# First full raw-semaphore kernel: embedding gather, bilinear pair interaction in split float32r, and the three-layer top MLP

A Trainium2 kernel in raw Bass, reviewed for correctness before it was run.

## The reference

~~~python
import numpy as np
import jax
import jax.numpy as jnp
def _softmax(x, axis=-1):
    return jax.nn.softmax(x, axis=axis)
def _gelu(x):
    return jax.nn.gelu(x, approximate=True)
def _silu(x):
    return jax.nn.silu(x)
def _sigmoid(x):
    return jax.nn.sigmoid(x)
def _layernorm(x, axis=-1, eps=1e-05):
    m = jnp.mean(x, axis=axis, keepdims=True)
    v = jnp.var(x, axis=axis, keepdims=True)
    return (x - m) / jnp.sqrt(v + eps)
def _scatter_add(tgt, idx, src, axis=0):
    return tgt.at[idx].add(src)
def _segment_sum(src, seg, n):
    return jax.ops.segment_sum(src, seg, n)
kernel_name = 'mk_dlrm_tower_d1_rec_r8_343027'
def setup_inputs(seed: int=0):
    np.random.seed(seed)
    _w = jnp.asarray
    def _rec_inputs():
        import jax
        import jax.numpy as jnp
        _tk = jax.random.key(seed)
        dense_ctx = jax.random.normal(jax.random.fold_in(_tk, 190), (2048, 16), jnp.float32)
        ids = jnp.stack([jax.random.randint(jax.random.fold_in(_tk, 200 + f), (2048,), 0, v, jnp.int32) for f, v in enumerate([1000, 1000, 1000, 1250, 1250, 1250, 1250, 1000, 12500, 125000, 1250, 1250, 1000, 1000, 12500, 125000, 1250, 125000, 1250, 12500, 1250, 12500, 12500, 1250, 1000, 1250, 1000, 1250, 1250, 12500, 1250, 1250])], axis=1)
        tbl_0 = 0.05 * jax.random.normal(jax.random.fold_in(_tk, 500 + 0), (1000, 64), jnp.float32)
        tbl_1 = 0.05 * jax.random.normal(jax.random.fold_in(_tk, 500 + 1), (1000, 64), jnp.float32)
        tbl_2 = 0.05 * jax.random.normal(jax.random.fold_in(_tk, 500 + 2), (1000, 64), jnp.float32)
        tbl_3 = 0.05 * jax.random.normal(jax.random.fold_in(_tk, 500 + 3), (1250, 64), jnp.float32)
        tbl_4 = 0.05 * jax.random.normal(jax.random.fold_in(_tk, 500 + 4), (1250, 64), jnp.float32)
        tbl_5 = 0.05 * jax.random.normal(jax.random.fold_in(_tk, 500 + 5), (1250, 64), jnp.float32)
        tbl_6 = 0.05 * jax.random.normal(jax.random.fold_in(_tk, 500 + 6), (1250, 64), jnp.float32)
        tbl_7 = 0.05 * jax.random.normal(jax.random.fold_in(_tk, 500 + 7), (1000, 64), jnp.float32)
        tbl_8 = 0.05 * jax.random.normal(jax.random.fold_in(_tk, 500 + 8), (12500, 64), jnp.float32)
        tbl_9 = 0.05 * jax.random.normal(jax.random.fold_in(_tk, 500 + 9), (125000, 64), jnp.float32)
        tbl_10 = 0.05 * jax.random.normal(jax.random.fold_in(_tk, 500 + 10), (1250, 64), jnp.float32)
        tbl_11 = 0.05 * jax.random.normal(jax.random.fold_in(_tk, 500 + 11), (1250, 64), jnp.float32)
        tbl_12 = 0.05 * jax.random.normal(jax.random.fold_in(_tk, 500 + 12), (1000, 64), jnp.float32)
        tbl_13 = 0.05 * jax.random.normal(jax.random.fold_in(_tk, 500 + 13), (1000, 64), jnp.float32)
        tbl_14 = 0.05 * jax.random.normal(jax.random.fold_in(_tk, 500 + 14), (12500, 64), jnp.float32)
        tbl_15 = 0.05 * jax.random.normal(jax.random.fold_in(_tk, 500 + 15), (125000, 64), jnp.float32)
        tbl_16 = 0.05 * jax.random.normal(jax.random.fold_in(_tk, 500 + 16), (1250, 64), jnp.float32)
        tbl_17 = 0.05 * jax.random.normal(jax.random.fold_in(_tk, 500 + 17), (125000, 64), jnp.float32)
        tbl_18 = 0.05 * jax.random.normal(jax.random.fold_in(_tk, 500 + 18), (1250, 64), jnp.float32)
        tbl_19 = 0.05 * jax.random.normal(jax.random.fold_in(_tk, 500 + 19), (12500, 64), jnp.float32)
        tbl_20 = 0.05 * jax.random.normal(jax.random.fold_in(_tk, 500 + 20), (1250, 64), jnp.float32)
        tbl_21 = 0.05 * jax.random.normal(jax.random.fold_in(_tk, 500 + 21), (12500, 64), jnp.float32)
        tbl_22 = 0.05 * jax.random.normal(jax.random.fold_in(_tk, 500 + 22), (12500, 64), jnp.float32)
        tbl_23 = 0.05 * jax.random.normal(jax.random.fold_in(_tk, 500 + 23), (1250, 64), jnp.float32)
        tbl_24 = 0.05 * jax.random.normal(jax.random.fold_in(_tk, 500 + 24), (1000, 64), jnp.float32)
        tbl_25 = 0.05 * jax.random.normal(jax.random.fold_in(_tk, 500 + 25), (1250, 64), jnp.float32)
        tbl_26 = 0.05 * jax.random.normal(jax.random.fold_in(_tk, 500 + 26), (1000, 64), jnp.float32)
        tbl_27 = 0.05 * jax.random.normal(jax.random.fold_in(_tk, 500 + 27), (1250, 64), jnp.float32)
        tbl_28 = 0.05 * jax.random.normal(jax.random.fold_in(_tk, 500 + 28), (1250, 64), jnp.float32)
        tbl_29 = 0.05 * jax.random.normal(jax.random.fold_in(_tk, 500 + 29), (12500, 64), jnp.float32)
        tbl_30 = 0.05 * jax.random.normal(jax.random.fold_in(_tk, 500 + 30), (1250, 64), jnp.float32)
        tbl_31 = 0.05 * jax.random.normal(jax.random.fold_in(_tk, 500 + 31), (1250, 64), jnp.float32)
        _rk = jax.random.fold_in(_tk, 7)
        W_top1 = 0.0441942 * jax.random.normal(jax.random.fold_in(_tk, 801), (512, 512), jnp.float32)
        W_top2 = 0.0441942 * jax.random.normal(jax.random.fold_in(_tk, 802), (512, 256), jnp.float32)
        W_top3 = 0.0625 * jax.random.normal(jax.random.fold_in(_tk, 803), (256, 1), jnp.float32)
        b_top1 = jnp.zeros((512,), jnp.float32)
        b_top2 = jnp.zeros((256,), jnp.float32)
        return (dense_ctx, ids, tbl_0, tbl_1, tbl_2, tbl_3, tbl_4, tbl_5, tbl_6, tbl_7, tbl_8, tbl_9, tbl_10, tbl_11, tbl_12, tbl_13, tbl_14, tbl_15, tbl_16, tbl_17, tbl_18, tbl_19, tbl_20, tbl_21, tbl_22, tbl_23, tbl_24, tbl_25, tbl_26, tbl_27, tbl_28, tbl_29, tbl_30, tbl_31, W_top1, b_top1, W_top2, b_top2, W_top3)
    dense_ctx, ids, tbl_0, tbl_1, tbl_2, tbl_3, tbl_4, tbl_5, tbl_6, tbl_7, tbl_8, tbl_9, tbl_10, tbl_11, tbl_12, tbl_13, tbl_14, tbl_15, tbl_16, tbl_17, tbl_18, tbl_19, tbl_20, tbl_21, tbl_22, tbl_23, tbl_24, tbl_25, tbl_26, tbl_27, tbl_28, tbl_29, tbl_30, tbl_31, W_top1, b_top1, W_top2, b_top2, W_top3 = _rec_inputs()
    def _L0_rec_setup():
        import jax, jax.numpy as jnp
        import numpy as np
        BATCH = 1024
        NUM_FIELDS = 32
        EMBED_DIM = 64
        NUM_IX = NUM_FIELDS * (NUM_FIELDS - 1) // 2
        key = jax.random.key(seed)
        kx, kk = jax.random.split(key)
        x = jax.random.normal(kx, (BATCH, NUM_FIELDS, EMBED_DIM), dtype=jnp.float32)
        fan = EMBED_DIM + EMBED_DIM
        limit = float(np.sqrt(6.0 / fan))
        kernel = jax.random.uniform(kk, (EMBED_DIM, NUM_IX, EMBED_DIM), dtype=jnp.float32, minval=-limit, maxval=limit)
        return {'x': x, 'kernel': kernel}
    _L0_rec_all = _L0_rec_setup()
    _L0_rec_in = {k: v for k, v in _L0_rec_all.items() if k in ('kernel',)}
    del _L0_rec_all
    return {'dense_ctx': dense_ctx, 'ids': ids, 'tbl_0': tbl_0, 'tbl_1': tbl_1, 'tbl_2': tbl_2, 'tbl_3': tbl_3, 'tbl_4': tbl_4, 'tbl_5': tbl_5, 'tbl_6': tbl_6, 'tbl_7': tbl_7, 'tbl_8': tbl_8, 'tbl_9': tbl_9, 'tbl_10': tbl_10, 'tbl_11': tbl_11, 'tbl_12': tbl_12, 'tbl_13': tbl_13, 'tbl_14': tbl_14, 'tbl_15': tbl_15, 'tbl_16': tbl_16, 'tbl_17': tbl_17, 'tbl_18': tbl_18, 'tbl_19': tbl_19, 'tbl_20': tbl_20, 'tbl_21': tbl_21, 'tbl_22': tbl_22, 'tbl_23': tbl_23, 'tbl_24': tbl_24, 'tbl_25': tbl_25, 'tbl_26': tbl_26, 'tbl_27': tbl_27, 'tbl_28': tbl_28, 'tbl_29': tbl_29, 'tbl_30': tbl_30, 'tbl_31': tbl_31, 'W_top1': W_top1, 'b_top1': b_top1, 'W_top2': W_top2, 'b_top2': b_top2, 'W_top3': W_top3, 'L0_rec_kernel': _L0_rec_in['kernel']}
def reference(dense_ctx, ids, tbl_0, tbl_1, tbl_2, tbl_3, tbl_4, tbl_5, tbl_6, tbl_7, tbl_8, tbl_9, tbl_10, tbl_11, tbl_12, tbl_13, tbl_14, tbl_15, tbl_16, tbl_17, tbl_18, tbl_19, tbl_20, tbl_21, tbl_22, tbl_23, tbl_24, tbl_25, tbl_26, tbl_27, tbl_28, tbl_29, tbl_30, tbl_31, W_top1, b_top1, W_top2, b_top2, W_top3, L0_rec_kernel):
    import jax
    import jax.numpy as jnp
    def _L0_rec_ref(x, kernel):
        import jax, jax.numpy as jnp
        import numpy as np
        BATCH = 1024
        NUM_FIELDS = 32
        EMBED_DIM = 64
        NUM_IX = NUM_FIELDS * (NUM_FIELDS - 1) // 2
        num_fields = x.shape[1]
        row, col = np.triu_indices(num_fields, k=1)
        p = x[:, row]
        q = x[:, col]
        out = jnp.einsum('bni,oni,bno->bn', p, kernel, q)
        return out
    e = jnp.stack([tbl_0[ids[:, 0]], tbl_1[ids[:, 1]], tbl_2[ids[:, 2]], tbl_3[ids[:, 3]], tbl_4[ids[:, 4]], tbl_5[ids[:, 5]], tbl_6[ids[:, 6]], tbl_7[ids[:, 7]], tbl_8[ids[:, 8]], tbl_9[ids[:, 9]], tbl_10[ids[:, 10]], tbl_11[ids[:, 11]], tbl_12[ids[:, 12]], tbl_13[ids[:, 13]], tbl_14[ids[:, 14]], tbl_15[ids[:, 15]], tbl_16[ids[:, 16]], tbl_17[ids[:, 17]], tbl_18[ids[:, 18]], tbl_19[ids[:, 19]], tbl_20[ids[:, 20]], tbl_21[ids[:, 21]], tbl_22[ids[:, 22]], tbl_23[ids[:, 23]], tbl_24[ids[:, 24]], tbl_25[ids[:, 25]], tbl_26[ids[:, 26]], tbl_27[ids[:, 27]], tbl_28[ids[:, 28]], tbl_29[ids[:, 29]], tbl_30[ids[:, 30]], tbl_31[ids[:, 31]]], axis=1)
    z = _L0_rec_ref(e, L0_rec_kernel)
    z = z.reshape(z.shape[0], -1)
    h = jnp.concatenate([z, dense_ctx], axis=1)
    h = jnp.maximum(h @ W_top1 + b_top1, 0.0)
    h = jnp.maximum(h @ W_top2 + b_top2, 0.0)
    y = h @ W_top3
    return y
_drawn_inputs = setup_inputs
def setup_inputs(seed=0):
    import zlib
    import numpy as np
    out = dict(_drawn_inputs(seed))
    spreads = {'b_top1': (0.0, 0.1), 'b_top2': (0.0, 0.1)}
    factors = {}
    for name, (base, spread) in spreads.items():
        noise = np.random.default_rng([zlib.crc32(name.encode()), seed]).standard_normal(out[name].shape)
        drawn = base * np.exp(spread * noise) if base else spread * noise
        out[name] = jnp.asarray(drawn.astype(out[name].dtype))
    for name, factor in factors.items():
        out[name] = (out[name] * factor).astype(out[name].dtype)
    return out
~~~

## The kernel

A first version; none has passed the check yet.

The kernel gathers 32 embedding fields per 512-row chunk and transposes each field with a duplicate copy. It contracts each field with the pair kernels using high and low float32r halves, to keep near-fp32 accuracy in two matmul passes. Products with the partner fields are reduced by a sliding 0/1 selector matmul into rows of z, which go to a DRAM scratch. The MLP buffers reuse the front of the split kernel's SBUF space, and their loads start during the last chunk so that the MLP can follow at once.

~~~python
import numpy as np
import concourse.bass as bass
import concourse.mybir as mybir
from contextlib import ExitStack
F32 = mybir.dt.float32
F32R = mybir.dt.float32r
I32 = mybir.dt.int32
ALU = mybir.AluOpType
ACT = mybir.ActivationFunctionType
P = 128
B, FIELDS, D = 2048, 32, 64
DENSE = 16
H1, H2 = 512, 256
CHUNK = 512
CHUNKS = B // CHUNK
TILES = CHUNK // P
IDS_HALF = FIELDS // 2
GROUPS = [(j, k) for j in range(1, FIELDS) for k in range((j + 1) // 2)]
NG = len(GROUPS)
PAIRS = NG // 2
QUADS = NG // 4
BLOCKS = 2 * NG // P
QUADS_PER_BLOCK = QUADS // BLOCKS
FIRST = {j: GROUPS.index((j, 0)) for j in range(1, FIELDS)}
LAST = {j: FIRST[j] + (j + 1) // 2 - 1 for j in range(1, FIELDS)}
K_BLOCK = 1024
K_BLOCKS = NG * P // K_BLOCK
LANDING = 8
PRODUCT_SLOTS = 4
def transpose_before_pair(f):
    return 0 if f <= 2 else FIRST[f - 1] // 2 + 1
def z_row(q):
    return P * (q // 64) + 32 * (q % 4) + 2 * (q % 64 // 4)
def build(nc, ids, dense_t, tables, kern, w1, b1, w2, b2, w3, out):
    z_dram = nc.dram_tensor("z_scratch", [CHUNKS, BLOCKS, P, CHUNK], F32, kind="Internal").ap()
    ctx = ExitStack()
    with ctx:
        def sem(name):
            return ctx.enter_context(nc.semaphore(name))
        def sb(name, shape, dt=F32, on=ctx):
            return on.enter_context(nc.sbuf_tensor(name, shape, dt))
        selector = sb("selector", [P, 62])
        identity = sb("identity", [P, P])
        b1_sb = sb("b1_sb", [P, H1 // P])
        b2_sb = sb("b2_sb", [P, H2 // P])
        w3_sb = sb("w3_sb", [P, H2 // P])
        ids_sb = [sb(f"ids_sb{h}", [P, TILES, IDS_HALF], I32) for h in range(2)]
        pair_phase = ExitStack()
        k_split = sb("k_split", [P, NG * P], F32R, pair_phase)
        xt = sb("xt", [P, FIELDS // 2, CHUNK], F32, pair_phase)
        x_hi = sb("x_hi", [P, 2, CHUNK], F32R, pair_phase)
        x_lo = sb("x_lo", [P, 2, CHUNK], F32R, pair_phase)
        landing = sb("landing", [P, LANDING, TILES, D], F32, pair_phase)
        product = sb("product", [P, PRODUCT_SLOTS, 2, CHUNK], F32, pair_phase)
        k_raw = product[:, 0:2].rearrange("p a b n -> p a (b n)")
        doubled = sb("doubled", [P, 2, TILES, 2, D], F32, pair_phase)
        z_stage = sb("z_stage", [P, CHUNK], F32, pair_phase)
        pair_phase.close()
        mlp_phase = ExitStack()
        w1_sb = sb("w1_sb", [P, H1 // P, H1], F32, mlp_phase)
        w2_sb = sb("w2_sb", [P, H1 // P, H2], F32, mlp_phase)
        z_sb = sb("z_sb", [P, CHUNKS, BLOCKS, CHUNK], F32, mlp_phase)
        h1_sb = sb("h1_sb", [P, 2, H1 // P, CHUNK], F32, mlp_phase)
        h2_sb = sb("h2_sb", [P, CHUNKS, H2 // P, CHUNK], F32, mlp_phase)
        y_sb = sb("y_sb", [P, CHUNK], F32, mlp_phase)
        mlp_phase.close()
        mlp_bytes = 4 * (4 * H1 + 4 * H2 + CHUNKS * BLOCKS * CHUNK + 2 * 4 * CHUNK + CHUNKS * 2 * CHUNK + CHUNK)
        mlp_free_pair = -(-mlp_bytes // (4 * P)) // 2 + 1
        t_ps = ctx.enter_context(nc.psum_tensor("t_ps", [P, 2, 2, CHUNK], F32))
        x_ps = ctx.enter_context(nc.psum_tensor("x_ps", [P, 2, CHUNK], F32))
        z_ps = ctx.enter_context(nc.psum_tensor("z_ps", [P, 2, CHUNK], F32))
        ids_loaded = [sem(f"ids_loaded{h}") for h in range(2)]
        gathered = [sem(f"gathered{s}") for s in range(LANDING)]
        doubles_made = sem("doubles_made")
        transposed = sem("transposed")
        hi_made = sem("hi_made")
        lo_made = sem("lo_made")
        xt_copied = sem("xt_copied")
        t_done = sem("t_done")
        products_done = sem("products_done")
        summed = sem("summed")
        z_copied = sem("z_copied")
        z_stored = sem("z_stored")
        k_loaded = [sem(f"k_loaded{s}") for s in range(2)]
        k_rounded = sem("k_rounded")
        k_split_done = sem("k_split_done")
        zeroed = sem("zeroed")
        constants = sem("constants")
        small_loaded = sem("small_loaded")
        w_loaded = sem("w_loaded")
        z_loaded = [sem(f"z_loaded{c}") for c in range(CHUNKS)]
        dense_loaded = [sem(f"dense_loaded{c}") for c in range(CHUNKS)]
        l1_done = sem("l1_done")
        h1_made = sem("h1_made")
        l2_done = sem("l2_done")
        h2_made = sem("h2_made")
        l3_done = sem("l3_done")
        y_made = sem("y_made")
        y_stored = sem("y_stored")
        block = ctx.enter_context(nc.Block())
        @block.sync
        def _(sp):
            def load_ids(c, h):
                rows = ids[bass.ds(c * CHUNK, CHUNK), h * IDS_HALF:(h + 1) * IDS_HALF]
                sp.dma_start(ids_sb[h][:], rows.rearrange("(t p) f -> p t f", p=P)).then_inc(ids_loaded[h], 16)
            load_ids(0, 0)
            load_ids(0, 1)
            for n in range(K_BLOCKS):
                if n >= 2:
                    sp.wait_ge(k_split_done, n - 1)
                for half in range(2):
                    sp.dma_start(k_raw[half * D:(half + 1) * D, n % 2, :],
                                 kern[:, n * K_BLOCK:(n + 1) * K_BLOCK]).then_inc(k_loaded[n % 2], 16)
            sp.dma_start(b1_sb[:], b1.rearrange("(p m) -> p m", p=P)).then_inc(small_loaded, 16)
            sp.dma_start(b2_sb[:], b2.rearrange("(p m) -> p m", p=P)).then_inc(small_loaded, 16)
            sp.dma_start(w3_sb[:], w3.rearrange("(p m) -> p m", p=P)).then_inc(small_loaded, 16)
            def chunk(c, more):
                for b in range(BLOCKS):
                    sp.wait_ge(z_copied, (c + 1) * BLOCKS + b + 1)
                    sp.dma_start(z_dram[bass.ds(c, 1), b].rearrange("a p n -> (a p) n"), z_stage[:])\
                      .then_inc(z_stored, 16)
                    if more and b == 0:
                        sp.wait_ge(transposed, (c + 1) * FIELDS + IDS_HALF)
                        load_ids(c + 1, 0)
                if more:
                    sp.wait_ge(transposed, (c + 2) * FIELDS)
                    load_ids(c + 1, 1)
            with sp.Fori(0, CHUNKS - 1) as c:
                chunk(c, True)
            sp.wait_ge(t_done, CHUNKS * PAIRS + mlp_free_pair)
            sp.dma_start(w1_sb[:], w1.rearrange("(k p) n -> p k n", p=P)).then_inc(w_loaded, 16)
            sp.dma_start(w2_sb[:], w2.rearrange("(k p) n -> p k n", p=P)).then_inc(w_loaded, 16)
            def load_z(c):
                sp.wait_ge(z_stored, 16 * BLOCKS * (c + 1))
                sp.dma_start(z_sb[:, c], z_dram[c].rearrange("b p n -> p b n")).then_inc(z_loaded[c], 16)
            def load_dense(c):
                sp.wait_ge(z_loaded[c], 16)
                for m in range(DENSE):
                    row = z_row(LAST[2 * m + 1]) + 1
                    sp.dma_start(z_sb[row % P:row % P + 1, c, row // P, :],
                                 dense_t[m:m + 1, c * CHUNK:(c + 1) * CHUNK]).then_inc(dense_loaded[c], 16)
            for c in range(CHUNKS - 1):
                load_z(c)
            for c in range(CHUNKS - 1):
                load_dense(c)
            chunk(CHUNKS - 1, False)
            load_z(CHUNKS - 1)
            load_dense(CHUNKS - 1)
            sp.wait_ge(y_made, CHUNKS)
            sp.dma_start(out.rearrange("(c n) o -> c (n o)", c=CHUNKS), y_sb[0:97:32, :]).then_inc(y_stored, 16)
            sp.wait_ge(y_stored, 16)
        @block.gpsimd
        def _(pool):
            pool.memset(identity[:], 0.0).then_inc(zeroed, 1)
            pool.wait_ge(zeroed, 1)
            pool.affine_select(out=identity[:], in_=identity[:], compare_op=ALU.not_equal, fill=1.0, base=0,
                               pattern=[[-1, P]], channel_multiplier=1).then_inc(constants, 1)
            with pool.Fori(0, CHUNKS) as c:
                for f in range(FIELDS):
                    h, col = f // IDS_HALF, f % IDS_HALF
                    if col == 0:
                        pool.wait_ge(ids_loaded[h], (c + 1) * 16)
                    pool.wait_ge(doubles_made, (c + 1) * FIELDS + f - LANDING + 1)
                    for t in range(TILES):
                        pool.indirect_dma_start(
                            out=landing[:, f % LANDING, t, :], out_offset=None, in_=tables[f][:, :],
                            in_offset=bass.IndirectOffsetOnAxis(ap=ids_sb[h][:, t, col:col + 1], axis=0),
                        ).then_inc(gathered[f % LANDING], 16)
        @block.tensor
        def _(pe):
            pe.sem_inc(transposed, FIELDS)
            pe.sem_inc(t_done, PAIRS)
            pe.sem_inc(summed, QUADS)
            pe.wait_ge(constants, 3)
            def transpose_field(c, f):
                pe.wait_ge(doubles_made, (c + 1) * FIELDS + f + 1)
                pe.wait_ge(xt_copied, (c + 1) * FIELDS + f - 1)
                pe.wait_ge(lo_made, (c + 1) * (FIELDS - 1) + (f - 2 if f >= 2 else f - 1))
                for t in range(TILES):
                    last = pe.transpose(x_ps[:, f % 2, t * P:(t + 1) * P],
                                        doubled[:, f % 2, t].rearrange("p a d -> p (a d)"), identity[:])
                last.then_inc(transposed, 1)
            def contract_pair(c, p):
                pe.wait_ge(products_done, (c + 1) * PAIRS + p - 1)
                for g in range(2):
                    q = 2 * p + g
                    j, k = GROUPS[q]
                    if k == 0:
                        pe.wait_ge(lo_made, (c + 1) * (FIELDS - 1) + j)
                    if q % (K_BLOCK // P) == 0:
                        pe.wait_ge(k_split_done, q // (K_BLOCK // P) + 1)
                    w = k_split[:, q * P:(q + 1) * P]
                    pe.matmul(t_ps[:, p % 2, g, :], w, x_hi[:, j % 2, :], start=True, stop=False)
                    last = pe.matmul(t_ps[:, p % 2, g, :], w, x_lo[:, j % 2, :], start=False, stop=True)
                last.then_inc(t_done, 1)
            def sum_quad(c, Q):
                b, r = Q // QUADS_PER_BLOCK, Q % QUADS_PER_BLOCK
                if r == 0:
                    pe.wait_ge(z_copied, (c + 1) * BLOCKS + b - 1)
                pe.wait_ge(products_done, (c + 1) * PAIRS + 2 * Q + 2)
                for s in range(4):
                    last = pe.matmul(z_ps[32 * s:32 * s + 32, b % 2, :], selector[:, 30 - 2 * r:62 - 2 * r],
                                     product[:, (2 * Q + s // 2) % PRODUCT_SLOTS, s % 2, :],
                                     start=(r == 0), stop=(r == QUADS_PER_BLOCK - 1), skip_group_check=True)
                last.then_inc(summed, 1)
            with pe.Fori(0, CHUNKS) as c:
                for p in range(PAIRS):
                    for f in range(FIELDS):
                        if transpose_before_pair(f) == p:
                            transpose_field(c, f)
                    contract_pair(c, p)
                    if p % 2 and p > 1:
                        sum_quad(c, p // 2 - 1)
                sum_quad(c, QUADS - 1)
            pe.wait_ge(w_loaded, 32)
            pe.wait_ge(small_loaded, 48)
            def layer1(c):
                pe.wait_ge(z_loaded[c], 16)
                pe.wait_ge(dense_loaded[c], 16 * DENSE)
                for m in range(H1 // P):
                    if c:
                        pe.wait_ge(h1_made, (c - 1) * 4 + m + 1)
                    for k in range(BLOCKS):
                        last = pe.matmul(t_ps[:, m // 2, m % 2, :], w1_sb[:, k, m * P:(m + 1) * P],
                                         z_sb[:, c, k, :], start=(k == 0), stop=(k == BLOCKS - 1))
                    last.then_inc(l1_done, 1)
            def layer2(c):
                pe.wait_ge(h1_made, (c + 1) * 4)
                for m in range(H2 // P):
                    if c:
                        pe.wait_ge(h2_made, (c - 1) * 2 + m + 1)
                    for k in range(H1 // P):
                        last = pe.matmul(x_ps[:, m, :], w2_sb[:, k, m * P:(m + 1) * P],
                                         h1_sb[:, c % 2, k, :], start=(k == 0), stop=(k == H1 // P - 1))
                    last.then_inc(l2_done, 1)
            layer1(0)
            for c in range(CHUNKS):
                if c + 1 < CHUNKS:
                    layer1(c + 1)
                layer2(c)
            pe.wait_ge(h2_made, CHUNKS * 2)
            pe.wait_ge(z_copied, (CHUNKS + 1) * BLOCKS)
            for k in range(H2 // P):
                for c in range(CHUNKS):
                    last = pe.matmul(z_ps[32 * c:32 * c + 1, 0, :], w3_sb[:, k:k + 1], h2_sb[:, c, k, :],
                                     start=(k == 0), stop=(k == H2 // P - 1), skip_group_check=True)
            last.then_inc(l3_done, 1)
        @block.scalar
        def _(act):
            act.sem_inc(doubles_made, FIELDS)
            act.sem_inc(xt_copied, FIELDS)
            act.sem_inc(z_copied, BLOCKS)
            for n in range(K_BLOCKS):
                act.wait_ge(k_loaded[n % 2], 32 * (n // 2 + 1))
                act.activation(k_split[:, n * K_BLOCK:(n + 1) * K_BLOCK], k_raw[:, n % 2, :], ACT.Copy)\
                   .then_inc(k_rounded, 1)
            def double_field(c, f):
                act.wait_ge(gathered[f % LANDING], (c * (FIELDS // LANDING) + f // LANDING + 1) * 16 * TILES)
                act.wait_ge(transposed, (c + 1) * FIELDS + f - 1)
                rows = landing[:, f % LANDING].rearrange("p t (a d) -> p t a d", a=1).to_broadcast((P, TILES, 2, D))
                act.activation(doubled[:, f % 2], rows, ACT.Copy).then_inc(doubles_made, 1)
            def take_field(c, f):
                half = slice(D * (f % 2), D * (f % 2) + D)
                act.wait_ge(transposed, (c + 1) * FIELDS + f + 1)
                if f:
                    if f >= 3:
                        act.wait_ge(t_done, (c + 1) * PAIRS + LAST[f - 2] // 2 + 1)
                    else:
                        act.wait_ge(t_done, c * PAIRS + LAST[f + FIELDS - 2 if f == 1 else FIELDS - 2] // 2 + 1)
                    act.activation(x_hi[:, f % 2, :], x_ps[:, f % 2, :], ACT.Copy).then_inc(hi_made, 1)
                act.wait_ge(products_done, c * PAIRS + (FIRST[FIELDS - 1] + f // 2) // 2 + 1)
                act.activation(xt[half, f // 2, :], x_ps[half, f % 2, :], ACT.Copy).then_inc(xt_copied, 1)
            def take_block(c, b):
                act.wait_ge(summed, (c + 1) * QUADS + (b + 1) * QUADS_PER_BLOCK)
                if b:
                    act.wait_ge(z_stored, (c * BLOCKS + b) * 16)
                else:
                    act.wait_ge(z_stored, c * BLOCKS * 16)
                act.activation(z_stage[:], z_ps[:, b % 2, :], ACT.Copy).then_inc(z_copied, 1)
            with act.Fori(0, CHUNKS) as c:
                double_field(c, 0)
                double_field(c, 1)
                for p in range(PAIRS):
                    for f in range(FIELDS):
                        if transpose_before_pair(f) == p:
                            take_field(c, f)
                            if f + 2 < FIELDS:
                                double_field(c, f + 2)
                    if p % (2 * QUADS_PER_BLOCK) == 1 and p > 1:
                        take_block(c, p // (2 * QUADS_PER_BLOCK) - 1)
                take_block(c, BLOCKS - 1)
            act.wait_ge(small_loaded, 48)
            def hidden1(c):
                for m in range(H1 // P):
                    act.wait_ge(l1_done, c * 4 + m + 1)
                    if c >= 2 and m == 0:
                        act.wait_ge(l2_done, (c - 1) * 2)
                    act.activation(h1_sb[:, c % 2, m, :], t_ps[:, m // 2, m % 2, :], ACT.Relu,
                                   bias=b1_sb[:, m:m + 1]).then_inc(h1_made, 1)
            def hidden2(c):
                for m in range(H2 // P):
                    act.wait_ge(l2_done, c * 2 + m + 1)
                    act.activation(h2_sb[:, c, m, :], x_ps[:, m, :], ACT.Relu,
                                   bias=b2_sb[:, m:m + 1]).then_inc(h2_made, 1)
            hidden1(0)
            for c in range(CHUNKS):
                if c + 1 < CHUNKS:
                    hidden1(c + 1)
                hidden2(c)
        @block.vector
        def _(dve):
            dve.memset(selector[:], 0.0).then_inc(zeroed, 1)
            dve.wait_ge(zeroed, 2)
            dve.memset(selector[0:D, 30:31], 1.0).then_inc(constants, 1)
            dve.memset(selector[D:P, 31:32], 1.0).then_inc(constants, 1)
            dve.sem_inc(lo_made, FIELDS - 1)
            dve.sem_inc(products_done, PAIRS)
            for n in range(K_BLOCKS):
                dve.wait_ge(k_rounded, n + 1)
                cols = slice(n * K_BLOCK, (n + 1) * K_BLOCK)
                dve.tensor_tensor(k_split[D:P, cols], k_raw[D:P, n % 2, :], k_split[D:P, cols].bitcast(F32),
                                  op=ALU.subtract).then_inc(k_split_done, 1)
            def take_field(c, f):
                dve.wait_ge(hi_made, c * (FIELDS - 1) + f)
                dve.tensor_tensor(x_lo[:, f % 2, :], x_ps[:, f % 2, :], x_hi[:, f % 2, :].bitcast(F32),
                                  op=ALU.subtract).then_inc(lo_made, 1)
            def multiply_pair(c, p):
                q = 2 * p
                (j, k), (j2, k2) = GROUPS[q], GROUPS[q + 1]
                if k == 0 or k2 == 0:
                    dve.wait_ge(xt_copied, (c + 1) * FIELDS + (j2 if k2 == 0 else j) + 1)
                dve.wait_ge(t_done, (c + 1) * PAIRS + p + 1)
                dve.wait_ge(summed, (c + 1) * QUADS + p // 2 - 1)
                slot = p % PRODUCT_SLOTS
                if j == j2:
                    last = dve.tensor_tensor(product[:, slot], t_ps[:, p % 2], xt[:, k:k + 2, :], op=ALU.mult)
                else:
                    dve.tensor_tensor(product[:, slot, 0], t_ps[:, p % 2, 0], xt[:, k, :], op=ALU.mult)
                    last = dve.tensor_tensor(product[:, slot, 1], t_ps[:, p % 2, 1], xt[:, k2, :], op=ALU.mult)
                last.then_inc(products_done, 1)
            with dve.Fori(0, CHUNKS) as c:
                for p in range(PAIRS):
                    for f in range(1, FIELDS):
                        if transpose_before_pair(f) == p:
                            take_field(c, f)
                    multiply_pair(c, p)
            dve.wait_ge(l3_done, 1)
            for c in range(CHUNKS):
                dve.tensor_copy(y_sb[32 * c:32 * c + 1, :], z_ps[32 * c:32 * c + 1, 0, :]).then_inc(y_made, 1)
def pair_index(i, j):
    return i * (FIELDS - 1) - i * (i - 1) // 2 + (j - i - 1)
def kernel(**inputs):
    import concourse.bacc as bacc
    from concourse.bass_utils import run_bass_kernel_spmd
    k_in = np.asarray(inputs["L0_rec_kernel"])
    kern = np.zeros((D, NG, 2, D), k_in.dtype)
    w1_in = np.asarray(inputs["W_top1"])
    w1 = np.zeros_like(w1_in)
    for q, (j, k) in enumerate(GROUPS):
        for h in range(2):
            row = z_row(q) + h
            if 2 * k + h < j:
                n = pair_index(2 * k + h, j)
                kern[:, q, h] = k_in[:, n]
                w1[row] = w1_in[n]
            else:
                w1[row] = w1_in[FIELDS * (FIELDS - 1) // 2 + k]
    arrays = {
        "ids": np.ascontiguousarray(inputs["ids"]),
        "dense_t": np.ascontiguousarray(np.asarray(inputs["dense_ctx"]).T),
        "kern": kern.reshape(D, NG * P),
        "w1": w1,
        "b1": np.ascontiguousarray(np.asarray(inputs["b_top1"]).reshape(-1, P).T).reshape(-1),
        "w2": np.ascontiguousarray(inputs["W_top2"]),
        "b2": np.ascontiguousarray(np.asarray(inputs["b_top2"]).reshape(-1, P).T).reshape(-1),
        "w3": np.ascontiguousarray(np.asarray(inputs["W_top3"]).reshape(-1, P).T).reshape(-1),
    }
    for f in range(FIELDS):
        arrays[f"tbl_{f}"] = np.ascontiguousarray(inputs[f"tbl_{f}"])
    nc = bacc.Bacc("TRN2", target_bir_lowering=False, num_devices=1)
    ap = {n: nc.dram_tensor(n, a.shape, mybir.dt.from_np(a.dtype), kind="ExternalInput").ap()
          for n, a in arrays.items()}
    out = nc.dram_tensor("y", (B, 1), F32, kind="ExternalOutput").ap()
    build(nc, ap["ids"], ap["dense_t"], [ap[f"tbl_{f}"] for f in range(FIELDS)], ap["kern"],
          ap["w1"], ap["b1"], ap["w2"], ap["b2"], ap["w3"], out)
    r = run_bass_kernel_spmd(nc, [arrays], core_ids=[0])
    return r.results[0]["y"]
~~~

## The check

The check is the build for the chip, then a run in the instruction-level simulator with its race detector on. The run must end, and the outputs must be finite and agree with the reference within bounds. The ways it can end:

A. it passes
B. a data race: two accesses to the same memory (SBUF, PSUM or DRAM) that nothing orders, a PSUM bank conflict among them
C. a semaphore race: a wait that different increments can meet, or an increment or clear that is not ordered with a wait and can change what the wait sees
D. deadlock or hang: instructions wait on each other for ever, whether the build finds the cycle, the simulator stops, or the run times out
E. NaN or inf turns up in an output or on the way
F. wrong values: finite, but they differ from the reference by more than the check allows
G. a read of memory that was never written or still holds another tile's data, or an access out of bounds
H. the build refuses the kernel: no space, an operand or instruction that the hardware rules do not allow, or a check of the builder such as low-precision accumulation
I. the chip stops the program with an error

## The review, before the run

**1. Startup semaphore `zeroed`.** Pool runs `pool.memset(identity[:], 0.0).then_inc(zeroed, 1)` and then `pool.wait_ge(zeroed, 1)`. DVE independently runs `dve.memset(selector[:], 0.0).then_inc(zeroed, 1)`. Nothing orders the two increments.

DVE's increment alone can satisfy Pool's wait. `affine_select` then reads and rewrites `identity` with no proof that Pool's own memset has completed. The Trainium skill's "GPSIMD Engine Reference" says consecutive Pool instructions are no barrier between cores, so completion has to come from the semaphore.

DVE's wait for 2 is sound because it needs both increments. `constants >= 3` is sound for the same reason. Only the wait for 1 is ambiguous, and it runs at the very start.

**2. Last chunk, SP against ACT.** After its loop, SP waits `t_done >= CHUNKS * PAIRS + mlp_free_pair`.
- `mlp_bytes` is 79872, or 156 groups, so `mlp_free_pair` is 79 and the target is 591. That means pair 78 of chunk 3. Only afterwards does SP run `chunk(CHUNKS - 1, False)`, which stores block 0.
- ACT reaches `take_block(3, 1)` at p=65 and waits `z_stored >= 13*16 = 208`. The thirteenth store is that same block 0.
- ACT's `take_field(24)` is at p=67, behind this wait. PE needs `lo_made` for j=24 at pair 72, because FIRST[24]=144.
- `t_done` therefore stops at 512+72=584, below 591. SP, PE, DVE and ACT wait in a ring. If the run gets this far, it hangs.

**3. PSUM bank of `x_ps`.** After `hi_made`, DVE's `x_lo` subtraction reads `x_ps[:, f % 2, :]` while ACT's `xt` copy reads half the partitions of the same bank. No semaphore orders these two reads. The Trainium skill's "PSUM — Partial Sum Buffer" counts read against read as a collision. Whether the detector does so too is uncertain.

**Checked and found safe**
- `gathered[s]`: four DMAs add 64 per use. Pool refills a slot only after `doubles_made` for field f-8.
- `ids_sb`: reloads wait for `transposed` of 16 or 32 fields, which implies the gathers have finished.
- `k_raw`: block n waits `k_split_done >= n-1`, and both half-loads are awaited as 32 per use. It aliases product slots 0 and 1, which DVE writes only after its split loop.
- `t_ps`: PE waits for products through p-2, and DVE waits `t_done`.
- `product`: pair p waits for quads through p//2-2, which matches four slots.
- `x_hi` and `x_lo`: ACT waits for pair LAST[f-2]//2. The previous chunk's fields 30 and 31 are covered.
- `xt`: overwriting waits for the previous chunk's group (31, f//2).
- `x_ps` reuse by PE waits for both `xt_copied` and `lo_made`.
- `z_ps`: block b waits for the copy of b-2. The four selector outputs lie in separate quadrants, so the start flags do not clear one another.
- `z_stage` and `z_dram`: one store is in flight at a time, and reloads wait for the full count.
- MLP overlay: 79872 bytes cover groups 0–155, and pair 78 ends at group 157, so reuse is clean.
- SBUF is about 204 KB of 208 KiB, and PSUM uses exactly eight banks.
- Layout: `z_row(64b+4r+s)=128b+32s+2r` agrees with the selector. The 16 dense rows fall on the zero-kernel halves, and `xt` there is already initialised, so no NaN arises.
- Numerics: high and low halves on both operands give all four product terms.

**Least trust:** `pool.wait_ge(zeroed, 1)`, since it is met earliest. The chunk 3 ring stands behind it.

Chances: A 1%, B 12%, C 47%, D 34%, E 1%, F 1%, G 1%, H 3%, I 0%.

Forecast: C

## The result

The version failed with a semaphore race.

~~~text
SemaphoreRace: Pool (I-312) waits for semaphore $124 zeroed >= 1, which can be met by Pool (I-308) (incremented it to 1) and also by DVE (I-3191) (incremented it to 2): on hardware the wait may pass after either.
~~~

## The repair

A later version passed the same check. Against the failing version:

~~~diff
--- before.py
+++ after.py
@@ -73,7 +73,6 @@
         gathered = [sem(f"gathered{s}") for s in range(LANDING)]
         doubles_made = sem("doubles_made")
         transposed = sem("transposed")
-        hi_made = sem("hi_made")
         lo_made = sem("lo_made")
         xt_copied = sem("xt_copied")
         t_done = sem("t_done")
@@ -84,7 +83,9 @@
         k_loaded = [sem(f"k_loaded{s}") for s in range(2)]
         k_rounded = sem("k_rounded")
         k_split_done = sem("k_split_done")
-        zeroed = sem("zeroed")
+        fields_started = sem("fields_started")
+        identity_zeroed = sem("identity_zeroed")
+        selector_zeroed = sem("selector_zeroed")
         constants = sem("constants")
         small_loaded = sem("small_loaded")
         w_loaded = sem("w_loaded")
@@ -127,32 +128,14 @@
                     load_ids(c + 1, 1)
             with sp.Fori(0, CHUNKS - 1) as c:
                 chunk(c, True)
-            sp.wait_ge(t_done, CHUNKS * PAIRS + mlp_free_pair)
-            sp.dma_start(w1_sb[:], w1.rearrange("(k p) n -> p k n", p=P)).then_inc(w_loaded, 16)
-            sp.dma_start(w2_sb[:], w2.rearrange("(k p) n -> p k n", p=P)).then_inc(w_loaded, 16)
-            def load_z(c):
-                sp.wait_ge(z_stored, 16 * BLOCKS * (c + 1))
-                sp.dma_start(z_sb[:, c], z_dram[c].rearrange("b p n -> p b n")).then_inc(z_loaded[c], 16)
-            def load_dense(c):
-                sp.wait_ge(z_loaded[c], 16)
-                for m in range(DENSE):
-                    row = z_row(LAST[2 * m + 1]) + 1
-                    sp.dma_start(z_sb[row % P:row % P + 1, c, row // P, :],
-                                 dense_t[m:m + 1, c * CHUNK:(c + 1) * CHUNK]).then_inc(dense_loaded[c], 16)
-            for c in range(CHUNKS - 1):
-                load_z(c)
-            for c in range(CHUNKS - 1):
-                load_dense(c)
             chunk(CHUNKS - 1, False)
-            load_z(CHUNKS - 1)
-            load_dense(CHUNKS - 1)
             sp.wait_ge(y_made, CHUNKS)
             sp.dma_start(out.rearrange("(c n) o -> c (n o)", c=CHUNKS), y_sb[0:97:32, :]).then_inc(y_stored, 16)
             sp.wait_ge(y_stored, 16)
         @block.gpsimd
         def _(pool):
-            pool.memset(identity[:], 0.0).then_inc(zeroed, 1)
-            pool.wait_ge(zeroed, 1)
+            pool.memset(identity[:], 0.0).then_inc(identity_zeroed, 1)
+            pool.wait_ge(identity_zeroed, 1)
             pool.affine_select(out=identity[:], in_=identity[:], compare_op=ALU.not_equal, fill=1.0, base=0,
                                pattern=[[-1, P]], channel_multiplier=1).then_inc(constants, 1)
             with pool.Fori(0, CHUNKS) as c:
@@ -161,11 +144,30 @@
                     if col == 0:
                         pool.wait_ge(ids_loaded[h], (c + 1) * 16)
                     pool.wait_ge(doubles_made, (c + 1) * FIELDS + f - LANDING + 1)
+                    pool.sem_inc(fields_started, 1)
                     for t in range(TILES):
                         pool.indirect_dma_start(
                             out=landing[:, f % LANDING, t, :], out_offset=None, in_=tables[f][:, :],
                             in_offset=bass.IndirectOffsetOnAxis(ap=ids_sb[h][:, t, col:col + 1], axis=0),
                         ).then_inc(gathered[f % LANDING], 16)
+            pool.wait_ge(t_done, CHUNKS * PAIRS + mlp_free_pair)
+            pool.dma_start(w1_sb[:], w1.rearrange("(k p) n -> p k n", p=P)).then_inc(w_loaded, 16)
+            pool.dma_start(w2_sb[:], w2.rearrange("(k p) n -> p k n", p=P)).then_inc(w_loaded, 16)
+            def load_z(c):
+                pool.wait_ge(z_stored, 16 * BLOCKS * (c + 1))
+                pool.dma_start(z_sb[:, c], z_dram[c].rearrange("b p n -> p b n")).then_inc(z_loaded[c], 16)
+            def load_dense(c):
+                pool.wait_ge(z_loaded[c], 16)
+                for m in range(DENSE):
+                    row = z_row(LAST[2 * m + 1]) + 1
+                    pool.dma_start(z_sb[row % P:row % P + 1, c, row // P, :],
+                                 dense_t[m:m + 1, c * CHUNK:(c + 1) * CHUNK]).then_inc(dense_loaded[c], 16)
+            for c in range(CHUNKS - 1):
+                load_z(c)
+            for c in range(CHUNKS - 1):
+                load_dense(c)
+            load_z(CHUNKS - 1)
+            load_dense(CHUNKS - 1)
         @block.tensor
         def _(pe):
             pe.sem_inc(transposed, FIELDS)
@@ -267,7 +269,7 @@
                         act.wait_ge(t_done, (c + 1) * PAIRS + LAST[f - 2] // 2 + 1)
                     else:
                         act.wait_ge(t_done, c * PAIRS + LAST[f + FIELDS - 2 if f == 1 else FIELDS - 2] // 2 + 1)
-                    act.activation(x_hi[:, f % 2, :], x_ps[:, f % 2, :], ACT.Copy).then_inc(hi_made, 1)
+                    act.activation(x_hi[:, f % 2, :], x_ps[:, f % 2, :], ACT.Copy)
                 act.wait_ge(products_done, c * PAIRS + (FIRST[FIELDS - 1] + f // 2) // 2 + 1)
                 act.activation(xt[half, f // 2, :], x_ps[half, f % 2, :], ACT.Copy).then_inc(xt_copied, 1)
             def take_block(c, b):
@@ -309,8 +311,8 @@
                 hidden2(c)
         @block.vector
         def _(dve):
-            dve.memset(selector[:], 0.0).then_inc(zeroed, 1)
-            dve.wait_ge(zeroed, 2)
+            dve.memset(selector[:], 0.0).then_inc(selector_zeroed, 1)
+            dve.wait_ge(selector_zeroed, 1)
             dve.memset(selector[0:D, 30:31], 1.0).then_inc(constants, 1)
             dve.memset(selector[D:P, 31:32], 1.0).then_inc(constants, 1)
             dve.sem_inc(lo_made, FIELDS - 1)
@@ -321,7 +323,7 @@
                 dve.tensor_tensor(k_split[D:P, cols], k_raw[D:P, n % 2, :], k_split[D:P, cols].bitcast(F32),
                                   op=ALU.subtract).then_inc(k_split_done, 1)
             def take_field(c, f):
-                dve.wait_ge(hi_made, c * (FIELDS - 1) + f)
+                dve.wait_ge(xt_copied, (c + 1) * FIELDS + f + 1)
                 dve.tensor_tensor(x_lo[:, f % 2, :], x_ps[:, f % 2, :], x_hi[:, f % 2, :].bitcast(F32),
                                   op=ALU.subtract).then_inc(lo_made, 1)
             def multiply_pair(c, p):
~~~

## Which parts matter

Each of these was run through the same check:

- only the part of the repair at lines 270 to 270 (from `act.activation(x_hi[:, f % 2, :], x_ps[:, f % 2, :], ACT.Copy).then_in`) of the failing version: failed with a semaphore race, as before
- the repair without its part at lines 76 to 76 (from `hi_made = sem("hi_made")`) of the failing version: passed the check
- the repair without its part at lines 164 to 169 (from `for t in range(TILES):`) of the failing version: deadlocked ("DeadlockException: Deadlock detected! / simulate(): machine quiescent with 19 timeline(s) still parked — deadlock: /   core 0 I-225: parked on SemWait { wait: SyncWait { sync_type: semaphore, id: 142, ant_name: Some("y_made"), wait_mode: sem_ge_imm, wait_value: Some(4), wait_reg: None }, receive_overhead_ns: 0 }")

## Why

**The fault.** Two engines increment one startup semaphore, and one wait on it asks for less than the total. Pool runs `pool.memset(identity[:], 0.0).then_inc(zeroed, 1)` followed by `pool.wait_ge(zeroed, 1)`. DVE runs `dve.memset(selector[:], 0.0).then_inc(zeroed, 1)`. No line before these orders one memset after the other.

The value 1 can therefore come from either engine. The message shows the order seen in the simulation: Pool's I-308 brought the semaphore to 1 and DVE's I-3191 brought it to 2. In the opposite order DVE alone supplies the 1. Pool's wait then passes with no word that the identity memset has finished, and `affine_select` goes on to read and write `identity`. The checker objects because the wait can mean either event.

DVE's `dve.wait_ge(zeroed, 2)` is not ambiguous. There are only two increments, so it needs both. The message does not name it.

**What removes it.** The repair drops `zeroed` and gives each memset its own semaphore, `identity_zeroed` and `selector_zeroed`. Each has a single increment, and the engine that issues that memset waits for 1. Reaching 1 now means exactly one thing, so this is a cure and not a silencing. It also frees DVE from waiting for Pool's memset.

**What the part runs decide.**
- Dropping only the `hi_made` increment at line 270 leaves `zeroed` as it was, and the same kind of race is reported. That variant leaves DVE's wait on `hi_made` with no increment, so it is no test of the `x_hi` and `x_lo` ordering; it shows only that the failure does not need that increment.
- Keeping the `hi_made` declaration while taking the rest of the repair passes. That line has no effect.
- The repair without its part at lines 164 to 169 deadlocks. That variant has already taken the weight and z loads off SP and does not put them on Pool, so no engine issues them. `w_loaded` never rises, PE stays at `pe.wait_ge(w_loaded, 32)`, no y is made, and SP stays parked on `y_made` for 4. No semaphore race was reported there.

**Other lines of the repair.** The move of the loads from SP to Pool has nothing to do with this race. It removes a separate ring in the last chunk, found by reading and not run:
- SP waits for `t_done` 591, and the store of chunk 3 block 0 follows that wait in its code.
- ACT in `take_block(3, 1)` at p=65 waits for that store (`z_stored` 208). Its `take_field` for field 24 at p=67 comes later in its code.
- DVE at p=67 waits for the `hi_made` of field 24, ahead of `multiply_pair(3, 67)`.
- PE at pair 69 needs the products through pair 67. It stops with `t_done` at 512+69=581, short of 591.

DVE's new wait on `xt_copied` makes its read of `x_ps` follow both of ACT's reads. `fields_started` is incremented, but no printed line waits on it.

**Not settled.** Splitting `zeroed` alone was not run. Reading the code says that it would clear this message and, if nothing else is reported earlier, meet the ring. No run shows whether the checker would object to the two reads of one `x_ps` bank.

## On a chip

Harm on a chip is not established. The Trainium skill's "GPSIMD Engine Reference" warns of stale bytes when a Pool instruction reads partitions that a different core wrote in the instruction before, while here the memset and `affine_select` cover the same 128 partitions, so each core would normally meet its own writes. Nothing shown says that `affine_select` keeps that split, so the early pass is a real loss of ordering whose effect on data is unproven.

## The review in hindsight

The forecast was right in letter, line and semaphore. The deciding step was listing both incrementers of `zeroed` and asking which of them could satisfy the wait for 1, then clearing the wait for 2 because it needs both. Placing it at startup, ahead of the ring in chunk 3, decided the order of failure.

One number is wrong and one argument leaves out a condition. The wrong number is the ring's: "PE needs `lo_made` for j=24 at pair 72" led to "`t_done` therefore stops at 512+72=584". It assumed that DVE keeps multiplying. DVE's own loop runs `take_field(c, f)` before `multiply_pair(c, p)`, so it blocks at p=67, and `pe.wait_ge(products_done, (c + 1) * PAIRS + p - 1)` stops PE at pair 69, giving 581. The conclusion stands, since both are below 591.

The argument is "so completion has to come from the semaphore". The page does say that the next Pool instruction is not held back for the completion of the one before, but its stale-read rule concerns partitions written by a different core, and the two Pool instructions cover the same partitions. The checker's objection needs only the ambiguous wait.

## What to carry to other kernels

For each semaphore, list every increment and the engine that makes it, and for each wait ask which subsets of unordered increments reach its value. If two engines each increment once by 1 without order, a wait for 1 can be met by either and a wait for 2 needs both; give separate events separate semaphores. When tracing a suspected ring, follow every in-order engine to its first blocked line, because a stalled engine also withholds what comes later in its code. Read a failing part run with its removed lines in mind: a variant that drops the only loads deadlocks for that reason and says nothing about the ring in the failing version.
